# A change to a kernel

A Trainium2 kernel in raw Bass. Each change is traced through the code before it is run; then its result is given, and at the end why.

## The inputs

From the reference program:

~~~python
kernel_name = 'mk_adaln_d2_jaxref_r8_d1f6f8'
~~~

The reference program's inputs, by name, type and shape:

~~~text
L0_attn_x: float32 [16, 512, 128]
L0_attn_in_proj_w: float32 [128, 512]
L0_attn_conv_w: float32 [4, 1, 256]
L0_attn_conv_b: float32 [256]
L0_attn_x_proj_w: float32 [256, 48]
L0_attn_dt_proj_w: float32 [16, 256]
L0_attn_dt_proj_b: float32 [256]
L0_attn_A_log: float32 [256, 16]
L0_attn_D: float32 [256]
L0_attn_out_proj_w: float32 [256, 128]
L0_ffn_gate_w: float32 [8, 128]
L0_ffn_w1: float32 [8, 128, 512]
L0_ffn_b1: float32 [8, 512]
L0_ffn_w2: float32 [8, 512, 128]
L0_ffn_b2: float32 [8, 128]
L0_c: float32 [16, 128]
L0_wmod: float32 [128, 768]
L1_attn_Wq: float32 [128, 16, 64]
L1_attn_Wk: float32 [128, 16, 64]
L1_attn_Wv: float32 [128, 16, 64]
L1_attn_Wo: float32 [16, 64, 128]
L1_attn_proj: float32 [64, 64]
L1_attn_W1: float32 [128, 512]
L1_attn_b1: float32 [512]
L1_attn_W2: float32 [512, 128]
L1_attn_b2: float32 [128]
L1_attn_ln1_g: float32 [128]
L1_attn_ln1_b: float32 [128]
L1_attn_ln2_g: float32 [128]
L1_attn_ln2_b: float32 [128]
L1_ffn_gate_w: float32 [16, 128]
L1_ffn_w1: float32 [16, 64, 128]
L1_ffn_w2: float32 [16, 128, 64]
L1_ffn_sfc1: float32 [256, 128]
L1_ffn_sfc2: float32 [256, 128]
L1_ffn_sfc3: float32 [128, 256]
L1_c: float32 [16, 128]
L1_wmod: float32 [128, 768]
~~~

## The kernel

This version passes the check below. Parts that the changes do not touch are left out, as marked.

~~~python
from contextlib import ExitStack
import concourse.bass as bass
from concourse import mybir
F32 = mybir.dt.float32
F32R = mybir.dt.float32r
BF16 = mybir.dt.bfloat16
U32 = mybir.dt.uint32
ALU = mybir.AluOpType
ACT = mybir.ActivationFunctionType
AX = mybir.AxisListType
RMAX = bass.bass_isa.ReduceOp.max
P = 128
NB, T, D = 16, 512, 128
J = T // P
# ... lines 15 to 21 left out
FC = FF // P
# ... lines 23 to 28 left out
SC = 256 // P
# ... lines 30 to 36 left out
    at, where = 0, {}
# ... lines 38 to 42 left out
ONCE, ONCE_N = columns([("wmod0", 6 * D), ("wmod1", 6 * D), ("c0", NB), ("c1", NB),
                        ("wkT", HD), ("wqT", HD), ("proj", P)])
ONE, ONE_N = columns([("inw", 2 * DI), ("convw", G * TAPS), ("convb", G), ("xw", G * P), ("dtw", DI),
                      ("dtb", G), ("alog", G * NS), ("dskip", G), ("outw", G * D), ("gate", E0),
                      ("b1", E0 * FC), ("w2", E0 * FF), ("b2", J * D), ("wk", HD)])
TWO, TWO_N = columns([("wq", HD), ("mw1", E1 * HE), ("s1", SC * P), ("s2", SC * P), ("w1", FF),
# ... lines 49 to 54 left out
        self.sem, self.per = sem, per
# ... lines 56 to 59 left out
        self.eng, self.step_of, self.n, self.batch = eng, signal, 0, None
    def begin(self, batch):
        assert self.n in (0, self.step_of.per), (self.n, self.step_of.per)
        self.n, self.batch = 0, batch
    def step(self, ins):
        self.n += 1
        ins.then_inc(self.step_of.sem, 1)
        self.eng.wait_ge(*self.step_of(self.batch, self.n))
class Norm:
    def __init__(self, sb, sig, name, eps, xh=None):
# ... lines 70 to 75 left out
        self.sums, self.stats, self.veps, self.rstd, self.xhat, self.turned, self.out = (
            sig(name + "_" + n, 1) for n in ("sums", "stats", "veps", "rstd", "xhat", "turned", "out"))
def hold(eng, passed):
    eng.sem_inc(passed, 1)
def norm_dve(dve, ln, src, it, passed):
    norm_stats(dve, ln, src, it, passed)
    norm_apply(dve, ln, src, it)
# ... lines 83 to 92 left out
def norm_apply(dve, ln, src, it):
    dve.wait_ge(*ln.rstd(it, 1))
    for j in range(J):
        last = dve.tensor_scalar(ln.xh[:, j, :], src[:, j, :], ln.mv[:, j, 0:1], ln.rs[:, j:j + 1],
                                 ALU.subtract, ALU.mult)
    last.then_inc(ln.xhat.sem, 1)
# ... lines 99 to 104 left out
def norm_pe(pe, ln, ps, ident, it):
    pe.wait_ge(*ln.xhat(it, 1))
    for j in range(J):
        last = pe.transpose(ps[:, j * P:(j + 1) * P], ln.xh[:, j, :], ident)
    last.then_inc(ln.turned.sem, 1)
# ... lines 110 to 113 left out
def mid(ap, n):
    return ap.unsqueeze(1).to_broadcast([ap.shape[0], n, ap.shape[1]])
def inner(ap, m):
    return ap.unsqueeze(2).to_broadcast([ap.shape[0], ap.shape[1], m])
def adaln_depth2(nc, x, keep, once, one, up1, two, pick16, pickd, out):
    ctx = ExitStack()
    with ctx:
# ... lines 121 to 128 left out
        def sig(name, per):
            return Signal(sem(name), per)
        def sbuf(stack):
            def sb(name, shape, dt=F32):
                return stack.enter_context(nc.sbuf_tensor(name, shape, dt))
# ... lines 134 to 136 left out
        gate_rows = nc.dram_tensor("gate_rows", (4, NB, D), F32, kind="Internal").ap()
# ... lines 138 to 143 left out
        ident, iota, wv = (keep_sb[:, KEEP[n][0]:KEEP[n][0] + KEEP[n][1]] for n in ("ident", "iota", "wv"))
        modc = kept("modc", [P, 2, NB, 4])
# ... lines 146 to 150 left out
        banks = [ctx.enter_context(nc.psum_tensor(f"bank{n}", [P, T], F32))[:, :] for n in range(2)]
        pair = ctx.enter_context(nc.psum_tensor("banks23", [P, 2, T], F32))
        banks += [pair[:, n, :] for n in range(2)]
        banks += [ctx.enter_context(nc.psum_tensor(f"bank{n}", [P, T], F32))[:, :] for n in range(4, 8)]
# ... lines 155 to 262 left out
            S = sb("S", [P, T], BF16)
# ... lines 264 to 294 left out
            x2 = sb("x2", [P, J, D])
# ... lines 296 to 370 left out
            def batch_at(s, off):
                if not isinstance(s, int):
                    return s + off if off >= 0 else s - (-off)
                return s + off if 0 <= s + off < NB else None
            def roles(s):
                return tuple(batch_at(s, off) for off in (YES, BEF, NOW, NXT))
# ... lines 377 to 506 left out
                        act.activation(gT[:, :], bank1("gates")[:, 0:P], ACT.Copy).then_inc(gT_ok.sem, 1)
# ... lines 508 to 962 left out
                    def gates(b):
                        dve.wait_ge(*lexp(b, 1))
                        dve.wait_ge(*fsum(b, 0))
                        cB.step(dve.tensor_reduce(esum[:, :], ex[:, :, :], AX.X, ALU.add))
                        cB.step(dve.reciprocal(erec[:, :], esum[:, :]))
                        dve.wait_ge(*gturn(b, 0))
                        dve.tensor_tensor(gp[:, :, 0:E0], oh[:, :, :], inner(erec[:, :], E0),
                                          ALU.mult).then_inc(gw.sem, 1)
# ... lines 971 to 1084 left out
def sweep_two(nc, ctx, sem, sig, sbuf, banks, pair, ident, iota, wv, pq_dram, modc, ones, half, mxrun, nmx, two, pickd,
              gate_rows, x2_dram, h3_dram, kv_dram, out_v):
    with ExitStack() as part:
        sb = sbuf(part)
        two_sb = sb("two_sb", [P, TWO_N])
        def V2(name):
            at, n = TWO[name]
            return two_sb[:, at:at + n]
        b1c, b2r, g1, be1, g2, be2, gatew = (V2(n) for n in ("b1", "b2", "g1", "be1", "g2", "be2", "gate"))
# ... lines 1094 to 1106 left out
        h3 = sb("h3", [P, T])
        h3h = sb("h3h", [P, T], F32R)
        h3l = sb("h3l", [P, T], F32R)
# ... lines 1110 to 1123 left out
        at = sb("at", [P, 2, T])
        aT = sb("aT", [P, 2, T])
        o1T = sb("o1T", [P, T])
# ... lines 1127 to 1133 stand in the diff
        ee = sb("ee", [P, 2, T])
        hE = sb("hE", [P, FC, T])
        t6 = sb("t6", [P, J, D])
        x3 = sb("x3", [P, J, D])
        hT4 = sb("hT4", [P, T])
        h4h = sb("h4h", [P, T], F32R)
        h4l = sb("h4l", [P, T], F32R)
# ... lines 1141 to 1150 left out
        dT = sb("dT", [3 * 32, T], BF16)
        dR = sb("dR", [3 * 32, T])
        dRb = sb("dRb", [3 * 32, T], BF16)
        NX = MC + SC
        th = sb("th", [P, 2, T])
        sl = sb("sl", [P, 2, T])
        hm = sb("hm", [P, NX, T])
        fo = sb("fo", [P, J, D])
# ... lines 1159 to 1166 stand in the diff
         wo_ok, chainC) = (sig(n, p) for n, p in (
             ("sf", 1), ("hsb", 1), ("vsps", 2), ("evs_ok", 2), ("kvps", 2), ("kvb_ok", 1), ("qps", M), ("qd", M), ("qsq", M),
             ("qss", M), ("qu", M), ("qe", M), ("qt", M), ("qT_ok", M), ("num", M), ("rd_ok", M), ("at_ok", M),
             ("att", M), ("aT_ok", M), ("wo_ok", M), ("chainC", 2 * M)))
# ... lines 1171 to 1228 stand in the diff
                sp.dma_start(two_sb[:, :], two).then_inc(w_in, 16)
                sp.dma_start(pick[:, :, :], pickd).then_inc(w_in, 16)
                sp.dma_start(pq[:, :], pq_dram).then_inc(w_in, 16)
                def load_keys(c):
                    sp.wait_ge(*qd(c, 0))
                    sp.dma_start(h3[:, :], h3_dram[c]).then_inc(h3_in.sem, 16)
# ... lines 1235 to 1261 stand in the diff
                act.wait_ge(w_in, 48)
                for first in range(0, SPLIT_N, T):
# ... lines 1264 to 1270 stand in the diff
                    act.activation(h3h[:, :], h3[:, :], ACT.Copy).then_inc(h3_high.sem, 1)
                def square(m, c):
                    act.wait_ge(*qps(c, m + 1))
                    act.wait_ge(*qss(c, m - 1 if m >= 2 else 0))
                    act.activation(qsqb[:, m % 2, :], bankC(f"q{m}")[:, :], ACT.Square).then_inc(qsq.sem, 1)
# ... lines 1276 to 1278 left out
                def keys(c):
                    act.wait_ge(*kv_in(c, 16))
                    act.wait_ge(*kvb_ok(c, 0))
                    act.activation(sfac[:, :], kvl[:, HD + PR:], ACT.Exp, bias=nmx[:, 0:1]).then_inc(sf.sem, 1)
                    for s in range(2):
                        act.wait_ge(*vsps(c, s + 1))
                        act.activation(evs[:, s * T:(s + 1) * T], bankC(f"vs{s}")[:, :], ACT.Copy,
                                       scale=EPS_FEAT).then_inc(evs_ok.sem, 1)
# ... lines 1287 to 1295 left out
                def first_norm(d):
                    act.wait_ge(*L5.turned(d, 1))
                    act.wait_ge(*w2ps(d, 0))
                    act.activation(o1T[:, :], bankD("turn5")[:, :], ACT.Identity, scale=g1, bias=be1)\
                       .then_inc(L5.out.sem, 1)
                    act.wait_ge(*L5.out(d, 1))
                    act.activation(o1h[:, :], o1T[:, :], ACT.Copy).then_inc(o1_high.sem, 1)
# ... lines 1303 to 1327 stand in the diff
                    act.wait_ge(*xps(d, q + 1))
# ... lines 1329 to 1364 stand in the diff
                pool.memset(kvb[:, :, :], 0.0).then_inc(init, 1)
# ... lines 1366 to 1377 stand in the diff
                        norm_pool(pool, L6, half, d, passed)
                        pool.wait_ge(*L6.xhat(d, 1))
# ... lines 1380 to 1401 stand in the diff
                        w = halves("wq", s * T, T)
                    else:
# ... lines 1404 to 1422 stand in the diff
                                             wv[:, pr * P:(pr + 1) * P], start=True, stop=True)
                        last.then_inc(kvps.sem, 1)
                def residual(c):
                    pe.wait_ge(*L5.xhat(c, 0))
# ... lines 1427 to 1434 stand in the diff
                                            uq[:, m % 2, k * P:(k + 1) * P], ident)
                    last.then_inc(qt.sem, 1)
                def numerators(m, c):
                    s = m % 2
                    pe.wait_ge(*qT_ok(c, m + 1))
                    pe.wait_ge(*kvb_ok(c, 1))
                    pe.wait_ge(*at_ok(c, m))
                    for k in range(4):
                        at_k = (k % 2) * 2 * HW
# ... lines 1444 to 1451 stand in the diff
                                            at[:, m % 2, k * P:(k + 1) * P], ident)
                    last.then_inc(att.sem, 1)
                def output(m, c):
                    j, s = divmod(m, 2)
                    pe.wait_ge(*aT_ok(c, m + 1))
                    for k in range(4):
                        last = pe.matmul(banks[4][:, j * D:(j + 1) * D], aT[:, m % 2, k * P:(k + 1) * P],
# ... lines 1459 to 1473 stand in the diff
                            pe.matmul(banks[7][:, j * D:(j + 1) * D], o1T[:, j * P:(j + 1) * P], ident,
                                      start=False, stop=False, skip_group_check=True)
                    pe.wait_ge(*he(d, f + 1))
                    for j in range(J):
                        last = pe.matmul(banks[7][:, j * D:(j + 1) * D], hE[:, f, j * P:(j + 1) * P],
# ... lines 1479 to 1506 stand in the diff
                        pe.wait_ge(*d_mid(d, 1))
# ... lines 1508 to 1575 stand in the diff
                dve.wait_ge(w_in, 48)
                for n, first in enumerate(range(0, SPLIT_N, T)):
                    dve.wait_ge(w_high, n + 1)
                    dve.tensor_tensor(low[:, first:first + T], two_sb[:, first:first + T], high[:, first:first + T].bitcast(F32), ALU.subtract)\
# ... lines 1580 to 1585 left out
                cC, cD = Chain(dve, chainC), Chain(dve, chainD)
                attn = banks[4][:, :].rearrange("p (j d) -> p j d", j=J)
                ffn = banks[7][:, :].rearrange("p (j d) -> p j d", j=J)
                def low_half(low_part, x, high_half, high_ok, low_ok, it):
                    dve.wait_ge(*high_ok(it, 1))
                    dve.tensor_tensor(low_part[:, :], x[:, :], high_half[:, :].bitcast(F32), ALU.subtract)\
                       .then_inc(low_ok.sem, 1)
                def sum_keys(c):
                    dve.wait_ge(*h3_in(c, 16))
                    dve.wait_ge(*hsb(c, 0))
                    dve.tensor_reduce(hsum[:, :], h3[:, :], AX.X, ALU.add).then_inc(hsum_ok.sem, 1)
                    dve.wait_ge(*hsum_ok(c, 1))
                    dve.wait_ge(*vsps(c, 0))
                    dve.tensor_scalar(hsB[:, :], ones[:, :], hsum[:, 0:1], None, ALU.mult).then_inc(hsb.sem, 1)
# ... lines 1600 to 1611 left out
                def keys(c):
# ... lines 1613 to 1630 left out
                def quotient(m, c):
# ... lines 1632 to 1638 left out
                    dve.tensor_tensor(at[:, m % 2, :].rearrange("p (b h k) -> p b h k", b=2, h=4),
                                      heads[:, :, :, 0:DH], rds.unsqueeze(3).to_broadcast([P, 2, 4, DH]),
                                      ALU.mult).then_inc(at_ok.sem, 1)
# ... lines 1642 to 1650 stand in the diff
                def gates(d):
                    lg = bankD("lg")[:, 0:J * E1].rearrange("p (j e) -> p j e", j=J)
                    dve.wait_ge(*lg_ok(d, 1))
# ... lines 1654 to 1674 left out
                    dve.tensor_tensor(disp[:, :, :, 0:E1], oh1[:, :, :].unsqueeze(2).to_broadcast([P, J, 3, E1]),
                                      oh2[:, :, :].unsqueeze(2).to_broadcast([P, J, 3, E1]), ALU.add)\
                       .then_inc(disp_ok.sem, 1)
                def split_dispatch(d):
                    w = bankD("dT")
                    dve.wait_ge(*dT_ok(d, 1))
# ... lines 1681 to 1686 stand in the diff
                    dve.wait_ge(*th_ok(d, q + 1))
                    dve.wait_ge(*hm_ok(d, q - 1 if q >= 2 else 0))
                    dve.scalar_tensor_tensor(sl[:, q % 2, :], th[:, q % 2, :], 1.0, bankD(f"x{q}")[:, :],
                                             ALU.add, ALU.mult).then_inc(sl_ok.sem, 1)
                    dve.wait_ge(*sl_ok(d, q + 1))
                    dve.wait_ge(*yps(d, q + 1))
                    if q == 0:
# ... lines 1694 to 1752 stand in the diff
    import numpy as np
    import concourse.bacc as _bacc
    from concourse.bass_utils import run_bass_kernel_spmd as _run
    A = {k: np.asarray(v) for k, v in inputs.items()}
    def pack(where, width, parts):
        w = np.zeros((P, width), np.float32)
        for name, (first, n) in where.items():
# ... lines 1760 to 1764 left out
    def chunks(a, n):
# ... lines 1766 to 1771 left out
    ident = np.eye(P, dtype=np.float32)
# ... lines 1773 to 1799 left out
    two = pack(TWO, TWO_N, {
# ... lines 1801 to 1803 left out
        "be1": A["L1_attn_ln1_b"][:, None], "g2": np.tile(A["L1_attn_ln2_g"], (P, 1)),
        "be2": np.tile(A["L1_attn_ln2_b"], (P, 1)), "gate": A["L1_ffn_gate_w"].T,
# ... lines 1806 to 1820 left out
~~~

## The check

Each version is built for the chip and then run in the instruction-level simulator with its race detector on. The run must end, and the outputs must be finite and agree with the reference within bounds. A version can fail by a data race, a semaphore race, a deadlock, NaN or inf, wrong values, a read of memory that it has not written, or a refusal by the build. The simulator fills memory that was never written with NaN and refuses most reads of bytes that still belong to an earlier tile.

## Change 1, to the kernel above

~~~diff
--- before.py
+++ after.py
@@ -1127,7 +1127,9 @@
         o1h = sb("o1h", [P, T], F32R)
         o1l = sb("o1l", [P, T], F32R)
         x2 = sb("x2s", [P, J, D])
-        gab = sb("gab", [P, 2, D])
+        gab = sb("gab", [P, D])
+        gab2 = sb("gab2", [P, D])
+        nb1 = sb("nb1", [P, FC])
         gg = sb("gg", [P, D])
         gbe = sb("gbe", [P, D])
         vb = sb("vb", [P, 2, T])
@@ -1159,8 +1161,8 @@
         ob = sb("ob", [P, J, D])
         w_in, init, nmx_ok, passed, w_high, w_low = (
             sem(n) for n in ("w2_in", "init2", "nmx_ok", "passed2", "w_high", "w_low"))
-        h3_in, kv_in, x2_in, gab_in, res_out = (sig(n, 16) for n in ("h3_in", "kv_in", "x2_in", "gab_in", "res_out"))
-        gab_in.per = 32
+        h3_in, kv_in, x2_in, gab_in, gab2_in, res_out = (
+            sig(n, 16) for n in ("h3_in", "kv_in", "x2_in", "gab_in", "gab2_in", "res_out"))
         L5, L6, L7 = (Norm(sb, sig, n, e) for n, e in (("n5", EPS_ENC), ("n6", EPS_ENC), ("n7", EPS_MOD)))
         M = 2 * J
         (sf, hsb, vsps, evs_ok, kvps, kvb_ok, qps, qd, qsq, qss, qu, qe, qt, qT_ok, num, rd_ok, at_ok, att, aT_ok,
@@ -1171,58 +1173,72 @@
         hsum_ok, h3_high, h3_low, o1_high, o1_low, h4_high, h4_low, d_mid, d_rem, d_remb, d_low = (
             sig(n, 1) for n in ("hsum_ok", "h3_high", "h3_low", "o1_high", "o1_low", "h4_high", "h4_low", "d_mid", "d_rem",
                                 "d_remb", "d_low"))
-        (w1ps, vb_ok, ee_ok, em_ok, he, w2ps, gg_ok, t6a, t6b, x3_ok, lg_ok, gidx, gd_ok, gex_ok, disp_ok, dtp, dT_ok,
+        (w1ps, vb_ok, ee_ok, he, w2ps, gg_ok, t6a, t6b, x3_ok, x3_kept, lg_ok, gidx, gd_ok, gex_ok, disp_ok, dtp, dT_ok,
          xps, yps, th_ok, sl_ok, hm_ok, mo, fin, ob_ok, chainD) = (sig(n, p) for n, p in (
-             ("w1ps", FC), ("vb_ok", FC), ("ee_ok", FC), ("em_ok", FC), ("he", FC), ("w2ps", 1), ("gg_ok", 1), ("t6a", 1),
-             ("t6b", 1), ("x3_ok", 1), ("lg_ok", 1), ("gidx", 1), ("gd_ok", 1), ("gex_ok", 1), ("disp_ok", 1),
+             ("w1ps", FC), ("vb_ok", FC), ("ee_ok", FC), ("he", FC), ("w2ps", 1), ("gg_ok", 1), ("t6a", 1),
+             ("t6b", 1), ("x3_ok", 1), ("x3_kept", 1), ("lg_ok", 1), ("gidx", 1), ("gd_ok", 1), ("gex_ok", 1), ("disp_ok", 1),
              ("dtp", 1), ("dT_ok", 1), ("xps", NX), ("yps", NX), ("th_ok", NX), ("sl_ok", NX), ("hm_ok", NX),
              ("mo", 1), ("fin", 1), ("ob_ok", 1), ("chainD", 8)))
-        ringC = [("vs0", evs_ok, 1), ("vs1", evs_ok, 2), ("kv0", kvb_ok, 1), ("kv1", kvb_ok, 1)]
-        for t in range(M + 3):
-            if t < M:
-                ringC += [(f"q{t}", qsq, t + 1), (f"d{t}", qu, t + 1)]
-            if 1 <= t <= M:
-                ringC += [(f"t{t - 1}", qT_ok, t)]
-            if t >= 3:
-                ringC += [(f"a{t - 3}", aT_ok, t - 2)]
-        ringD = [("turn5", L5.out, 1)] + [(f"w{f}", vb_ok, f + 1) for f in range(FC)]
-        ringD += [("turn7", L7.out, 1), ("lg", gidx, 1)]
-        for q in range(NX):
-            if q == SC:
-                ringD += [("dT", d_rem, 1)]
-            ringD += [(f"x{q}", sl_ok, q + 1), (f"y{q}", hm_ok, q + 1)]
-        def make_ring(uses, first, size):
-            place = {name: n for n, (name, _, _) in enumerate(uses)}
+        SLOTS = M + 4
+        ATT, FEED, MOE, KEYS = 0, -1, -2, 1
+        XQ = {q + 1: q for q in range(NX)}
+        DOWN = {7: (0, 1), 8: (2, 3), 9: (4, 5), 10: (6, 7), 11: (8, 9)}
+        WF = {f + 1: f for f in range(FC)}
+        WD = {f + 2: f for f in range(FC)}
+        HALVES, NORM7 = 9, 10
+        def at_slot(slot, lag):
+            return slot - lag if 0 <= slot - lag < M else None
+        orderC, orderD = [], [("turn5", FEED, L5.out, 1), ("lg", MOE, gidx, 1)]
+        for slot in range(SLOTS):
+            if slot < M:
+                orderC += [(f"q{slot}", ATT, qsq, slot + 1), (f"d{slot}", ATT, qu, slot + 1)]
+            if at_slot(slot, 1) is not None:
+                orderC += [(f"t{slot - 1}", ATT, qT_ok, slot)]
+            if at_slot(slot, 3) is not None:
+                orderC += [(f"a{slot - 3}", ATT, aT_ok, slot - 2)]
+            if slot == HALVES:
+                orderC += [("vs0", KEYS, evs_ok, 1), ("vs1", KEYS, evs_ok, 2)]
+            if slot == HALVES + 1:
+                orderC += [("kv0", KEYS, kvb_ok, 1), ("kv1", KEYS, kvb_ok, 1)]
+            if slot == NORM7:
+                orderD += [("turn7", FEED, L7.out, 1)]
+            if slot in XQ:
+                q = XQ[slot]
+                orderD += [(f"x{q}", MOE, sl_ok, q + 1), (f"y{q}", MOE, hm_ok, q + 1)]
+            if slot in WF:
+                orderD += [(f"w{WF[slot]}", FEED, vb_ok, WF[slot] + 1)]
+            if slot == 1:
+                orderD += [("dT", MOE, d_rem, 1)]
+        def batch_at(s, off):
+            if not isinstance(s, int):
+                return s + off if off >= 0 else s - (-off)
+            return s + off if 0 <= s + off < NB else None
+        def make_ring(order, first, size):
+            place = {name: n for n, (name, _, _, _) in enumerate(order)}
             def bank(name):
                 return banks[first + place[name] % size]
-            def free(pe, name, b):
-                n = place[name]
-                if n >= size:
-                    _, done, count = uses[n - size]
-                    pe.wait_ge(*done(b, count))
-                else:
-                    back = max(k for k in range(len(uses)) if k % size == n % size)
-                    _, done, _ = uses[back]
-                    pe.wait_ge(*done(b, 0))
+            def free(pe, name, s):
+                at = place[name]
+                same = [u for n, u in enumerate(order) if n % size == at % size]
+                mine = [u for n, u in enumerate(order) if n % size == at % size and n < at]
+                for back, uses in ((0, mine), (1, same), (2, same)):
+                    for _, off, done, count in reversed(uses):
+                        batch = batch_at(s, off - back)
+                        if batch is not None:
+                            pe.wait_ge(*done(batch, count))
+                            return
             return bank, free
-        bankC, freeC = make_ring(ringC, 0, 2)
-        bankD, freeD = make_ring(ringD, 5, 2)
-        SLOTS = M + 4
-        def at_slot(slot, lag):
-            return slot - lag if 0 <= slot - lag < M else None
-        XQ = {7: (0, 1), 8: (2, 3), 9: (4, 5), 10: (6, 7), 11: (8, 9)}
-        DOWN = {8: (0, 1), 9: (2, 3), 10: (4, 5), 11: (6, 7)}
-        NORM7, GATES, DISPATCH, HALVES = 6, 7, 8, 9
-        WF = {1: (0, 1), 2: (2, 3)}
-        WD = {2: (0, 1), 3: (2, 3)}
+        bankC, freeC = make_ring(orderC, 0, 2)
+        bankD, freeD = make_ring(orderD, 5, 2)
+        def roles(s):
+            return tuple(batch_at(s, off) for off in (ATT, FEED, MOE, KEYS))
         def sweep(eng, step):
-            step(None, None, 0)
-            step(0, None, 1)
-            step(1, 0, 2)
-            with nc.Fori(2, NB - 1, engines=[eng.engine], hint_back_edge=True) as i:
-                step(i, i - 1, i + 1)
-            step(NB - 1, NB - 2, None)
-            step(None, NB - 1, None)
+            for s in range(-1, 3):
+                step(s)
+            with nc.Fori(3, NB - 1, engines=[eng.engine], hint_back_edge=True) as i:
+                step(i)
+            for s in range(NB - 1, NB + 2):
+                step(s)
         with nc.Block() as block:
             @block.sync
             def _(sp):
@@ -1235,27 +1251,33 @@
                     sp.wait_ge(*kvb_ok(c, 0))
                     sp.dma_start(kvl[:, :], kv_dram[c]).then_inc(kv_in.sem, 16)
                 def load_feed(d):
-                    sp.wait_ge(*x3_ok(d, 0))
+                    sp.wait_ge(*gg_ok(d, 0))
+                    sp.dma_start(gab[:, :], gate_rows[2, d].partition_broadcast(P)).then_inc(gab_in.sem, 16)
+                    sp.wait_ge(*x3_kept(d, 0))
+                    sp.wait_ge(*L7.xhat(d, 0))
                     sp.dma_start(x2[:, :, :].rearrange("p j d -> p (j d)"), x2_dram[d]).then_inc(x2_in.sem, 16)
-                    sp.wait_ge(*fin(d, 0))
-                    for k in range(2):
-                        sp.dma_start(gab[:, k, :], gate_rows[2 + k, d].partition_broadcast(P))\
-                          .then_inc(gab_in.sem, 16)
+                def load_gate(e):
+                    sp.wait_ge(*fin(e, 0))
+                    sp.dma_start(gab2[:, :], gate_rows[3, e].partition_broadcast(P)).then_inc(gab2_in.sem, 16)
                 def store(d):
                     sp.wait_ge(*ob_ok(d, 1))
                     sp.dma_start(out_v[d], ob[:, :, :]).then_inc(res_out.sem, 16)
-                load_keys(0)
-                load_keys(1)
-                load_feed(0)
-                load_keys(2)
-                store(0)
-                with sp.Fori(2, NB - 1) as i:
-                    load_feed(i - 1)
-                    load_keys(i + 1)
-                    store(i - 1)
-                for d in (NB - 2, NB - 1):
-                    load_feed(d)
-                    store(d)
+                def step(s):
+                    c, d, e, n = roles(s)
+                    if d is not None:
+                        load_feed(d)
+                    if e is not None:
+                        load_gate(e)
+                    if n is not None:
+                        load_keys(n)
+                    if e is not None:
+                        store(e)
+                for s in range(-1, 3):
+                    step(s)
+                with sp.Fori(3, NB - 1) as i:
+                    step(i)
+                for s in range(NB - 1, NB + 2):
+                    step(s)
                 sp.wait_ge(*res_out(NB, 0))
             @block.scalar
             def _(act):
@@ -1264,7 +1286,7 @@
                     act.activation(high[:, first:first + T], two_sb[:, first:first + T], ACT.Copy).then_inc(w_high, 1)
                 for first in range(0, HD, T):
                     act.activation(pq_high[:, first:first + T], pq[:, first:first + T], ACT.Copy).then_inc(w_high, 1)
-                act.wait_ge(nmx_ok, 1)
+                act.wait_ge(nmx_ok, 2)
                 def key_halves(c):
                     act.wait_ge(*h3_in(c, 16))
                     act.wait_ge(*qd(c, 0))
@@ -1303,25 +1325,30 @@
                 def elu(f, d):
                     act.wait_ge(*w1ps(d, f + 1))
                     act.wait_ge(*he(d, f - 1 if f >= 2 else 0))
-                    act.activation(vb[:, f % 2, :], bankD(f"w{f}")[:, :], ACT.Identity,
-                                   bias=b1c[:, f:f + 1]).then_inc(vb_ok.sem, 1)
-                    act.wait_ge(*em_ok(d, f + 1))
-                    act.activation(ee[:, f % 2, :], ee[:, f % 2, :], ACT.Exp).then_inc(ee_ok.sem, 1)
+                    act.activation(vb[:, f % 2, :], bankD(f"w{f}")[:, :], ACT.Identity, bias=b1c[:, f:f + 1])
+                    act.activation(ee[:, f % 2, :], bankD(f"w{f}")[:, :], ACT.Relu, scale=-1.0,
+                                   bias=nb1[:, f:f + 1]).then_inc(vb_ok.sem, 1)
+                    act.wait_ge(*vb_ok(d, f + 1))
+                    act.activation(ee[:, f % 2, :], ee[:, f % 2, :], ACT.Exp, scale=-1.0).then_inc(ee_ok.sem, 1)
                 def modulate(d):
                     act.wait_ge(*L7.turned(d, 1))
+                    act.wait_ge(*lg_ok(d, 0))
+                    act.activation(hT4[:, :], bankD("turn7")[:, :], ACT.Identity, scale=modc[:, 1, d, 3:4],
+                                   bias=modc[:, 1, d, 2:3]).then_inc(L7.out.sem, 1)
+                def feed_half(d):
+                    act.wait_ge(*L7.out(d, 1))
+                    act.wait_ge(*h4_low(d, 0))
                     act.wait_ge(*xps(d, 0))
                     act.wait_ge(*yps(d, 0))
-                    act.activation(hT4[:, :], bankD("turn7")[:, :], ACT.Identity, scale=modc[:, 1, d, 3:4],
-                                   bias=modc[:, 1, d, 2:3]).then_inc(L7.out.sem, 1)
-                    act.wait_ge(*L7.out(d, 1))
                     act.activation(h4h[:, :], hT4[:, :], ACT.Copy).then_inc(h4_high.sem, 1)
-                def gates(d):
-                    act.wait_ge(*gd_ok(d, 1))
+                def gates(e):
+                    act.wait_ge(*gd_ok(e, 1))
                     act.activation(gex[:, :], gd[:, :], ACT.Exp).then_inc(gex_ok.sem, 1)
-                def keep_dispatch(d):
-                    act.wait_ge(*dtp(d, 1))
-                    act.wait_ge(*yps(d, 0))
+                def keep_dispatch(e):
+                    act.wait_ge(*dtp(e, 1))
+                    act.wait_ge(*yps(e, 0))
                     act.activation(dT[:, :], bankD("dT")[0:96, :], ACT.Copy).then_inc(dT_ok.sem, 1)
+                def round_dispatch(d):
                     act.wait_ge(*d_rem(d, 1))
                     act.activation(dRb[64:96, :], dR[64:96, :], ACT.Copy).then_inc(d_remb.sem, 1)
                 def tanh(q, d):
@@ -1329,36 +1356,37 @@
                     act.wait_ge(*sl_ok(d, q - 1 if q >= 2 else 0))
                     act.activation(th[:, q % 2, :], bankD(f"x{q}")[:, :], ACT.Tanh, scale=0.5)\
                        .then_inc(th_ok.sem, 1)
-                def step(c, d, n):
+                def step(s):
+                    c, d, e, n = roles(s)
                     for slot in range(SLOTS):
-                        chunks = XQ.get(slot, ()) if d is not None else ()
+                        if e is not None and slot == 2:
+                            keep_dispatch(e)
+                        if n is not None and slot == HALVES:
+                            key_halves(n)
                         if c is not None and slot < M:
                             square(slot, c)
                         if d is not None and slot == 0:
                             first_norm(d)
-                        for q in chunks[:1]:
-                            tanh(q, d)
+                        if d is not None and slot == NORM7:
+                            modulate(d)
+                        if d is not None and slot == NORM7 + 1:
+                            feed_half(d)
+                        if e is not None and slot in XQ:
+                            tanh(XQ[slot], e)
                         if c is not None and slot < M:
                             feature(slot, c)
-                        if d is not None and slot == GATES:
-                            gates(d)
-                        if d is not None and slot == DISPATCH:
-                            keep_dispatch(d)
                         if c is not None and at_slot(slot, 1) is not None:
                             keep_features(at_slot(slot, 1), c)
-                        if d is not None:
-                            for f in WF.get(slot, ()):
-                                elu(f, d)
-                            if slot == NORM7:
-                                modulate(d)
-                        for q in chunks[1:]:
-                            tanh(q, d)
+                        if e is not None and slot == 0:
+                            gates(e)
+                        if e is not None and slot == 2:
+                            round_dispatch(e)
                         if c is not None and at_slot(slot, 3) is not None:
                             keep_quotient(at_slot(slot, 3), c)
+                        if d is not None and slot in WF:
+                            elu(WF[slot], d)
                         if n is not None and slot == HALVES:
-                            key_halves(n)
-                    if n is not None:
-                        keys(n)
+                            keys(n)
                 sweep(act, step)
             @block.gpsimd
             def _(pool):
@@ -1366,12 +1394,14 @@
                 pool.memset(disp[:, :, :, :], 0.0).then_inc(init, 1)
                 pool.tensor_scalar(nmx[:, :], mxrun[:, :], -1.0, None, ALU.mult).then_inc(nmx_ok, 1)
                 pool.wait_ge(w_in, 48)
-                def step(c, d, n):
+                pool.tensor_scalar(nb1[:, :], b1c, -1.0, None, ALU.mult).then_inc(nmx_ok, 1)
+                def step(s):
+                    c, d, e, n = roles(s)
                     if d is not None:
-                        pool.wait_ge(*gab_in(d, 32))
+                        pool.wait_ge(*gab_in(d, 16))
                         pool.wait_ge(*x3_ok(d, 0))
-                        pool.tensor_tensor(gg[:, :], g2, gab[:, 0, :], ALU.mult)
-                        pool.tensor_tensor(gbe[:, :], be2, gab[:, 0, :], ALU.mult).then_inc(gg_ok.sem, 1)
+                        pool.tensor_tensor(gg[:, :], g2, gab[:, :], ALU.mult)
+                        pool.tensor_tensor(gbe[:, :], be2, gab[:, :], ALU.mult).then_inc(gg_ok.sem, 1)
                         pool.wait_ge(*gg_ok(d, 1))
                         pool.wait_ge(*x2_in(d, 16))
                         pool.tensor_tensor(x2[:, :, :], x2[:, :, :], mid(gbe[:, :], J), ALU.add).then_inc(t6b.sem, 1)
@@ -1380,22 +1410,26 @@
                         pool.tensor_tensor(t6[:, :, :], L6.xh[:, :, :], mid(gg[:, :], J), ALU.mult).then_inc(t6a.sem, 1)
                         pool.wait_ge(*t6a(d, 1))
                         pool.wait_ge(*t6b(d, 1))
-                        pool.wait_ge(*ob_ok(d, 0))
-                        pool.wait_ge(*L7.xhat(d, 0))
-                        pool.tensor_tensor(x3[:, :, :], x2[:, :, :], t6[:, :, :], ALU.add).then_inc(x3_ok.sem, 1)
+                        pool.tensor_tensor(x2[:, :, :], x2[:, :, :], t6[:, :, :], ALU.add).then_inc(x3_ok.sem, 1)
                         norm_pool(pool, L7, half, d, passed)
                     if c is not None:
                         norm_pool(pool, L5, half, c, passed)
+                    if e is not None:
+                        pool.wait_ge(*fin(e, 1))
+                        pool.wait_ge(*x3_kept(e, 1))
+                        pool.wait_ge(*res_out(e, 0))
+                        pool.tensor_tensor(ob[:, :, :], x3[:, :, :], fo[:, :, :], ALU.add).then_inc(ob_ok.sem, 1)
                     if d is not None:
-                        pool.wait_ge(*fin(d, 1))
-                        pool.wait_ge(*res_out(d, 0))
-                        pool.tensor_tensor(ob[:, :, :], x3[:, :, :], fo[:, :, :], ALU.add).then_inc(ob_ok.sem, 1)
+                        pool.wait_ge(*x3_ok(d, 1))
+                        pool.wait_ge(*ob_ok(d, 0))
+                        hold(pool, passed)
+                        pool.tensor_copy(x3[:, :, :], x2[:, :, :]).then_inc(x3_kept.sem, 1)
                 sweep(pool, step)
             @block.tensor
             def _(pe):
                 pe.wait_ge(w_in, 48)
                 pe.wait_ge(w_low, (SPLIT_N + HD) // T)
-                def query(m, c, name):
+                def query(m, c, name, s_at):
                     j, s = divmod(m, 2)
                     done = qps if name == "q" else qd
                     if name == "q":
@@ -1404,19 +1438,19 @@
                         w = pq_high[:, s * T:(s + 1) * T], pq_low[:, s * T:(s + 1) * T]
                     if m == 0:
                         pe.wait_ge(*h3_low(c, 1))
-                    freeC(pe, f"{name}{m}", c)
+                    freeC(pe, f"{name}{m}", s_at)
                     split_product(pe, bankC(f"{name}{m}"), (h3h[:, j * P:(j + 1) * P], h3l[:, j * P:(j + 1) * P]),
                                   w).then_inc(done.sem, 1)
-                def value_sums(c):
+                def value_sums(c, s_at):
                     pe.wait_ge(*hsb(c, 1))
                     for s in range(2):
-                        freeC(pe, f"vs{s}", c)
+                        freeC(pe, f"vs{s}", s_at)
                         pe.matmul(bankC(f"vs{s}")[:, :], hsB[:, :], wv[:, s * T:(s + 1) * T],
                                   start=True, stop=True).then_inc(vsps.sem, 1)
-                def key_values(c):
+                def key_values(c, s_at):
                     pe.wait_ge(*kv_in(c, 16))
                     for s in range(2):
-                        freeC(pe, f"kv{s}", c)
+                        freeC(pe, f"kv{s}", s_at)
                         for r in range(PR // 2):
                             pr = s * (PR // 2) + r
                             last = pe.matmul(bankC(f"kv{s}")[:, r * P:(r + 1) * P], kvl[:, pr * P:(pr + 1) * P],
@@ -1427,8 +1461,8 @@
                     for j in range(J):
                         pe.matmul(banks[4][:, j * D:(j + 1) * D], h3[:, j * P:(j + 1) * P], ident,
                                   start=(j == 0), stop=False, skip_group_check=True)
-                def turn_features(m, c):
-                    freeC(pe, f"t{m}", c)
+                def turn_features(m, c, s_at):
+                    freeC(pe, f"t{m}", s_at)
                     pe.wait_ge(*qe(c, m + 1))
                     for k in range(4):
                         last = pe.transpose(bankC(f"t{m}")[:, k * P:(k + 1) * P],
@@ -1444,8 +1478,8 @@
                         last = pe.matmul(pair[:, k // 2, at_k:at_k + 2 * HW], qT[:, m % 2, k * P:(k + 1) * P],
                                          kvb[:, 4 * s + k, :], start=True, stop=True)
                     last.then_inc(num.sem, 1)
-                def turn_quotient(m, c):
-                    freeC(pe, f"a{m}", c)
+                def turn_quotient(m, c, s_at):
+                    freeC(pe, f"a{m}", s_at)
                     pe.wait_ge(*at_ok(c, m + 1))
                     for k in range(4):
                         last = pe.transpose(bankC(f"a{m}")[:, k * P:(k + 1) * P],
@@ -1459,15 +1493,16 @@
                                          wo[:, 4 * s + k, :], start=False, stop=(s == 1 and k == 3),
                                          skip_group_check=True)
                     last.then_inc(wo_ok.sem, 1)
-                def feed_first(f, d):
+                def feed_first(f, d, s_at):
                     if f == 0:
                         pe.wait_ge(*o1_low(d, 1))
-                    freeD(pe, f"w{f}", d)
+                    freeD(pe, f"w{f}", s_at)
                     split_product(pe, bankD(f"w{f}"), halves("w1", f * P, P), (o1h[:, :], o1l[:, :]))\
                         .then_inc(w1ps.sem, 1)
-                def feed_second(f, d):
+                def feed_second(f, d, moe):
                     if f == 0:
-                        pe.wait_ge(*fin(d, 0))
+                        if moe is not None:
+                            pe.wait_ge(*fin(moe, 0))
                         pe.matmul(banks[7][:, :], ones[0:1, :], b2r[0:1, :], start=True, stop=False,
                                   skip_group_check=True)
                         for j in range(J):
@@ -1479,28 +1514,28 @@
                                          w2[:, f, :], start=False, stop=(f == FC - 1), skip_group_check=True)
                     if f == FC - 1:
                         last.then_inc(w2ps.sem, 1)
-                def logits(d):
-                    freeD(pe, "lg", d)
+                def logits(d, s_at):
+                    freeD(pe, "lg", s_at)
                     pe.wait_ge(*L7.out(d, 1))
                     for j in range(J):
                         last = pe.matmul(bankD("lg")[:, j * E1:(j + 1) * E1], hT4[:, j * P:(j + 1) * P], gatew,
                                          start=True, stop=True)
                     last.then_inc(lg_ok.sem, 1)
-                def turn_dispatch(d):
-                    freeD(pe, "dT", d)
+                def turn_dispatch(d, s_at):
+                    freeD(pe, "dT", s_at)
                     pe.wait_ge(*disp_ok(d, 1))
                     for j in range(J):
                         last = pe.transpose(bankD("dT")[0:96, j * P:(j + 1) * P],
                                             disp[:, j, :, :].rearrange("p k e -> p (k e)"), ident)
                     last.then_inc(dtp.sem, 1)
-                def hidden(q, d):
+                def hidden(q, d, s_at):
                     w = halves("s1", q * P, P) if q < SC else halves("mw1", (q - SC) * P, P)
                     if q == 0:
                         pe.wait_ge(*h4_low(d, 1))
-                    freeD(pe, f"x{q}", d)
+                    freeD(pe, f"x{q}", s_at)
                     split_product(pe, bankD(f"x{q}"), w, (h4h[:, :], h4l[:, :])).then_inc(xps.sem, 1)
-                def factor(q, d):
-                    freeD(pe, f"y{q}", d)
+                def factor(q, d, s_at):
+                    freeD(pe, f"y{q}", s_at)
                     if q < SC:
                         last = split_product(pe, bankD(f"y{q}"), halves("s2", q * P, P), (h4h[:, :], h4l[:, :]))
                     else:
@@ -1508,68 +1543,63 @@
                         pe.wait_ge(*d_low(d, 1))
                         last = pe.matmul(bankD(f"y{q}"), pick[:, q - SC, :], dT[:, :], start=True, stop=True)
                     last.then_inc(yps.sem, 1)
-                def down(q, d):
+                def down(q, d, feed):
                     w = s3w[:, q, :] if q < SC else mw2[:, q - SC, :]
                     if q == 0:
-                        pe.wait_ge(*L6.xhat(d, 1))
+                        if feed is not None:
+                            pe.wait_ge(*L6.xhat(feed, 1))
+                        pe.wait_ge(*fin(d, 0))
                     pe.wait_ge(*hm_ok(d, q + 1))
                     for j in range(J):
                         last = pe.matmul(banks[7][:, j * D:(j + 1) * D], hm[:, q, j * P:(j + 1) * P], w,
                                          start=(q == 0 and j == 0), stop=(q == NX - 1), skip_group_check=True)
                     if q == NX - 1:
                         last.then_inc(mo.sem, 1)
-                def step(c, d, n):
+                def step(s):
+                    c, d, e, n = roles(s)
                     for slot in range(SLOTS):
-                        chunks = XQ.get(slot, ()) if d is not None else ()
                         if c is not None and slot < M:
-                            query(slot, c, "q")
-                        if d is not None and slot == 0:
-                            freeD(pe, "turn5", d)
-                            norm_pe(pe, L5, bankD("turn5"), ident, d)
-                        for q in chunks[:1]:
-                            hidden(q, d)
-                        if c is not None and slot >= M:
+                            query(slot, c, "q", s)
+                        if slot == 0:
+                            if d is not None:
+                                freeD(pe, "turn5", s)
+                                norm_pe(pe, L5, bankD("turn5"), ident, d)
+                            if e is not None:
+                                logits(e, s)
+                        if c is not None and at_slot(slot, 4) is not None:
                             output(at_slot(slot, 4), c)
                         if c is not None and slot < M:
-                            query(slot, c, "d")
+                            query(slot, c, "d", s)
                         if c is not None and slot == 3:
                             residual(c)
-                        if c is not None and 4 <= slot < M:
-                            output(at_slot(slot, 4), c)
-                        if d is not None:
-                            for f in WF.get(slot, ()):
-                                feed_first(f, d)
-                            for q in DOWN.get(slot, ()):
-                                down(q, d)
+                        if d is not None and slot == NORM7:
+                            freeD(pe, "turn7", s)
+                            norm_pe(pe, L7, bankD("turn7"), ident, d)
+                        if e is not None and slot in XQ:
+                            hidden(XQ[slot], e, s)
                         if c is not None and at_slot(slot, 1) is not None:
-                            turn_features(at_slot(slot, 1), c)
-                        if d is not None and slot == NORM7:
-                            freeD(pe, "turn7", d)
-                            norm_pe(pe, L7, bankD("turn7"), ident, d)
-                        for q in chunks[:1]:
-                            factor(q, d)
-                        for q in chunks[1:]:
-                            hidden(q, d)
+                            turn_features(at_slot(slot, 1), c, s)
+                        if e is not None and slot in XQ:
+                            factor(XQ[slot], e, s)
                         if c is not None and at_slot(slot, 2) is not None:
                             numerators(at_slot(slot, 2), c)
-                        for q in chunks[1:]:
-                            factor(q, d)
+                        if c is not None and at_slot(slot, 3) is not None:
+                            turn_quotient(at_slot(slot, 3), c, s)
                         if d is not None:
-                            for f in WD.get(slot, ()):
-                                feed_second(f, d)
-                        if c is not None and at_slot(slot, 3) is not None:
-                            turn_quotient(at_slot(slot, 3), c)
-                        if d is not None:
-                            if slot == NORM7:
-                                logits(d)
-                            if slot == DISPATCH - 1:
-                                turn_dispatch(d)
-                    if n is not None:
-                        value_sums(n)
-                        key_values(n)
-                    if d is not None:
-                        down(NX - 2, d)
-                        down(NX - 1, d)
+                            if slot in WF:
+                                feed_first(WF[slot], d, s)
+                            if slot in WD:
+                                feed_second(WD[slot], d, e)
+                        if e is not None:
+                            if slot == 1:
+                                turn_dispatch(e, s)
+                            for q in DOWN.get(slot, ()):
+                                down(q, e, d)
+                        if n is not None:
+                            if slot == HALVES:
+                                value_sums(n, s)
+                            if slot == HALVES + 1:
+                                key_values(n, s)
                 sweep(pe, step)
             @block.vector
             def _(dve):
@@ -1642,9 +1672,6 @@
                 def elu(f, d):
                     if f == 0:
                         dve.wait_ge(*w2ps(d, 0))
-                    dve.wait_ge(*vb_ok(d, f + 1))
-                    dve.wait_ge(*he(d, f - 1 if f >= 2 else 0))
-                    dve.tensor_scalar(ee[:, f % 2, :], vb[:, f % 2, :], 0.0, None, ALU.min).then_inc(em_ok.sem, 1)
                     dve.wait_ge(*ee_ok(d, f + 1))
                     dve.scalar_tensor_tensor(hE[:, f, :], ee[:, f % 2, :], -1.0, vb[:, f % 2, :],
                                              ALU.add, ALU.max).then_inc(he.sem, 1)
@@ -1681,6 +1708,7 @@
                     dve.tensor_tensor(dT[32:64, :], w[32:64, :], dT[32:64, :], ALU.subtract).then_inc(d_mid.sem, 1)
                     dve.wait_ge(*d_low(d, 0))
                     dve.tensor_tensor(dR[64:96, :], w[64:96, :], dT[64:96, :], ALU.subtract).then_inc(d_rem.sem, 1)
+                def low_dispatch(d):
                     dve.wait_ge(*d_remb(d, 1))
                     dve.tensor_tensor(dT[64:96, :], dR[64:96, :], dRb[64:96, :], ALU.subtract).then_inc(d_low.sem, 1)
                 def silu(q, d):
@@ -1694,59 +1722,62 @@
                         dve.wait_ge(*mo(d, 0))
                     dve.scalar_tensor_tensor(hm[:, q, :], sl[:, q % 2, :], 0.5, bankD(f"y{q}")[:, :],
                                              ALU.mult, ALU.mult).then_inc(hm_ok.sem, 1)
-                def step(c, d, n):
+                def step(s):
+                    c, d, e, n = roles(s)
                     cC.begin(c)
-                    cD.begin(d)
+                    cD.begin(e)
                     for slot in range(SLOTS):
-                        chunks = XQ.get(slot, ()) if d is not None else ()
+                        if e is not None and slot == 2:
+                            split_dispatch(e)
+                        if e is not None and slot == 3:
+                            low_dispatch(e)
+                        if n is not None and slot == HALVES:
+                            dve.wait_ge(*qd(n, 0))
+                            low_half(h3l, h3, h3h, h3_high, h3_low, n)
+                            sum_keys(n)
                         if c is not None and slot < M:
                             exponent(slot, c)
                         if d is not None and slot == 0:
                             dve.wait_ge(*w1ps(d, 0))
                             low_half(o1l, o1T, o1h, o1_high, o1_low, d)
-                        if c is not None and slot == SLOTS - 1:
-                            dve.wait_ge(*wo_ok(c, M))
-                            dve.wait_ge(*L5.turned(c, 0))
-                            norm_stats(dve, L5, attn, c, passed)
-                        if d is not None and slot == GATES:
-                            gates(d)
-                        if d is not None and slot == DISPATCH:
-                            split_dispatch(d)
-                        for q in chunks[:1]:
-                            silu(q, d)
-                        if c is not None and slot == SLOTS - 1:
-                            norm_apply(dve, L5, attn, c)
+                        if e is not None and slot == 0:
+                            gates(e)
                         if d is not None:
-                            for f in WF.get(slot, ()):
-                                elu(f, d)
-                            if slot == 4:
+                            if slot == 6:
                                 dve.wait_ge(*w2ps(d, 1))
                                 dve.wait_ge(*t6a(d, 0))
                                 norm_stats(dve, L6, ffn, d, passed)
+                            if slot == 7:
+                                norm_apply(dve, L6, ffn, d)
+                            if slot == NORM7 + 1:
+                                dve.wait_ge(*yps(d, 0))
+                                low_half(h4l, hT4, h4h, h4_high, h4_low, d)
+                            if slot in WD:
+                                elu(WD[slot], d)
+                        if e is not None and slot in XQ:
+                            silu(XQ[slot], e)
                         if c is not None and at_slot(slot, 2) is not None:
                             quotient(at_slot(slot, 2), c)
-                        for q in chunks[1:]:
-                            silu(q, d)
                         if d is not None:
-                            if slot == 4:
-                                norm_apply(dve, L6, ffn, d)
-                            if slot == 5:
+                            if slot == 8:
                                 dve.wait_ge(*x3_ok(d, 1))
                                 dve.wait_ge(*L7.turned(d, 0))
-                                norm_dve(dve, L7, x3, d, passed)
-                            if slot == NORM7:
-                                dve.wait_ge(*yps(d, 0))
-                                low_half(h4l, hT4, h4h, h4_high, h4_low, d)
-                        if n is not None and slot == HALVES:
-                            dve.wait_ge(*qd(n, 0))
-                            low_half(h3l, h3, h3h, h3_high, h3_low, n)
-                            sum_keys(n)
+                                norm_stats(dve, L7, x2, d, passed)
+                            if slot == 9:
+                                norm_apply(dve, L7, x2, d)
+                    if c is not None:
+                        dve.wait_ge(*wo_ok(c, M))
+                        dve.wait_ge(*L5.turned(c, 0))
+                        norm_stats(dve, L5, attn, c, passed)
                     if n is not None:
                         keys(n)
-                    if d is not None:
-                        dve.wait_ge(*mo(d, 1))
-                        dve.wait_ge(*ob_ok(d, 0))
-                        dve.tensor_tensor(fo[:, :, :], ffn, mid(gab[:, 1, :], J), ALU.mult).then_inc(fin.sem, 1)
+                    if c is not None:
+                        norm_apply(dve, L5, attn, c)
+                    if e is not None:
+                        dve.wait_ge(*mo(e, 1))
+                        dve.wait_ge(*ob_ok(e, 0))
+                        dve.wait_ge(*gab2_in(e, 16))
+                        dve.tensor_tensor(fo[:, :, :], ffn, mid(gab2[:, :], J), ALU.mult).then_inc(fin.sem, 1)
                 sweep(dve, step)
 def kernel(**inputs):
     import ml_dtypes
~~~

### Trace

1. The diff, hunk by hunk.
- Buffers: `gab` goes from [P,2,D] to [P,D], and `gab2` and `nb1` are new.
- Signals: `gab2_in` and `x3_kept` are added, `em_ok` goes, and `gab_in.per` is 16.
- Rings: `orderC`/`orderD` carry a role offset per use, over banks 0-1 and 5-6. `sweep` now has roles c=s, d=s-1, e=s-2, n=s+1 for s=-1..NB+1.
- SP: `load_feed` is split, with `load_gate(e)` and `store(e)`.
- ACT: `elu` uses Relu and Exp, `modulate`/`feed_half` and `keep_dispatch`/`round_dispatch` are split, and `keys(n)` moves into slot 9.
- Pool: `nb1` is made, x3 is built in place in `x2`, and `x3_kept` marks a copy.
- PE and DVE: slots are rearranged, and gates, dispatch and MoE move to batch e.

2. Constants. J=4, so M=8 and SLOTS=12. The old `WF` covers f 0..3, so FC=4. The old `XQ` with the two tail `down` calls gives NX=10. `XQ` covers slots 1..10, `DOWN` slots 7..11 with q 0..9, `WF` slots 1..4 and `WD` slots 2..5. Every chunk is run once.

3. Roles at the ends. s=-1 gives n=0 only; s=0 gives c=0, n=1; s=1 adds d=0; s=2 adds e=0. The loop runs i=3..14, with n at most 15. s=15 gives c=15, d=14, e=13; s=16 gives d=15, e=14; s=17 gives e=15. Each batch meets each role once.

4. Does PE issue bank uses in `orderD` order? Numbered: turn5 0, lg 1, x0 2, y0 3, w0 4, dT 5, x1 6, y1 7, w1 8, x2 9, y2 10, w2 11, x3 12, y3 13, w3 14, x4 15 up to y8 24, turn7 25, x9 26, y9 27. PE in slot 1 runs hidden, factor, feed_first, turn_dispatch; in slot 10 it runs turn7, hidden, factor. The orders agree, and 28 is even, so the bank parity carries over between steps.

5. `free` at the edges. turn5 at s=2 finds nothing earlier in its step. With back=1, x9 has no batch, so w3 with `batch_at(2,-2)=0` gives `vb_ok(0,4)`. lg at s=2 falls to turn7, `L7.out(0,1)`. At i=3 turn5 waits `sl_ok(0,10)`. At s=17, x0 skips turn5 (no batch 16) and takes x9 of batch 14. Each waits for the latest real user, which had itself waited for its predecessor.

6. `orderC`: 36 entries; slot 9 holds a6 30, vs0 31, vs1 32, and slot 10 holds a7 33, kv0 34, kv1 35. PE calls `turn_quotient` before `value_sums` and `key_values`, so the order matches. vs1 needs a6's `aT_ok`, which ACT gives by `keep_quotient(6)` before `keys(n)` in slot 9. a7 needs `evs_ok(n,1)`, from that same `keys`. kv1 needs a7 drained, in ACT slot 10. The next q0 waits `kvb_ok` of batch s. No cycle here.

7. Can slot 9 lock? ACT starts with `key_halves(n)`, waiting on `h3_in`; SP's load waits `qd(n,0)`, met by d7 in slot 7, and its earlier loads need only the previous step's results. DVE starts with `low_half` and `sum_keys`, giving `hsb`. PE then reaches `value_sums` needing at_ok(7) and hm_ok(6), both from earlier DVE slots. ACT's wait on `vsps` is met.

8. Dispatch chain. DVE gates in slot 0 need lg (PE slot 0) and ACT gates (slot 0). PE slot 1 turns dT once `hm_ok(e,1)` has come from silu 0. ACT slot 2 opens with `keep_dispatch`, DVE slot 2 with `split_dispatch`, then ACT `round_dispatch`, then DVE slot 3 `low_dispatch` before factor(2) needs `d_low`. y1 on dT's bank waits `d_rem`, the last printed bank read. It closes.

9. New ELU. Relu(-w-b1) gives -min(v,0), with `nb1=-b1`; Exp at scale -1 gives exp(min(v,0)); DVE takes max(ee-1, vb). That equals ELU. ACT waits `vb_ok` between writing and re-reading `ee`, and `he(d, f-1)` guards reuse of both halves. The single `vb_ok` rides the second bank read, and the Trainium skill's ScalarE queue is strict FIFO, so the bank is free then. `nb1` is written by Pool after `w_in`, and ACT waits `nmx_ok` 2. PSUM input on ScalarE is legal.

10. Is `hT4` overwritten while DVE still reads it? `modulate(d)` waits only `L7.turned` and `lg_ok(d,0)`, not `h4_low`. But PE's `hidden(0,e)` in slot 1 of that step waits `h4_low(d-1,1)`, and `L7.turned(d)` comes from PE at slot 10, after it. The order holds through PE. `h4h` is rewritten in slot 11 behind `h4_low(d,0)`, `xps(d,0)` and `yps(d,0)`, whose last increments come in PE slot 10.

11. Slot 10: y9 waits turn7's `L7.out`; ACT runs `modulate` before tanh 9, and PE turned batch d before x9. Not a cycle.

12. Bank 7. `feed_second(0,d)` waits `fin(e,0)`, meaning batch e-1 was read. `down(0,e)` waits `L6.xhat(d,1)`, from DVE slot 7 after slot 6 stats; PE stands at slot 7, and `w2ps` came in its slot 5. Pool reaches norm 6 without needing the end of this step. Next step's feed waits that `fin`. The start flag clears the whole bank per the Trainium skill's PSUM page, and only one group is open at a time.

13. `x2`/`x3`. The add into `x2` follows `t6a` and `t6b`. Readers are DVE stats and apply (slots 8-9) and the Pool copy; the reload waits `x3_kept(d,0)` and `L7.xhat(d,0)`. The copy into `x3` waits `ob_ok(d,0)`, so ob of e has read the old x3, and the next ob waits `x3_kept(e,1)`. Pool's ob for e follows L5 norm, whose DVE stats come at the step's end before `fin`. Linear.

14. Gates by DMA. `gab` reloads behind `gg_ok(d,0)`, `gab2` behind `fin(e,0)`, and `fin` waits `gab2_in(e,16)`. Each semaphore has one DMA in flight, and 16 is the full count.

15. `cD.begin(e)` follows the gates' batch. `em_ok` has no printed waiter left. Space grows by about 16 bytes a partition for `nb1`, semaphores by one net; neither total can be formed. The bodies of the DVE gates and keys are left out.

16. Weighing: no fault emerged on any printed path. The riskiest access is the rewrite of `hT4` in `modulate`, closed by PE's `pe.wait_ge(*h4_low(d, 1))` ahead of `norm_pe` for L7. The forecast is a pass, with the unseen helper lines as the remaining doubt.

Verdict before the run: it passes the check (chance of passing: 82 in 100).

### Result

The version passed the check. It also gave the right result on a Trainium2 chip.

## Why change 1 passed

A near version failed with a data race:

~~~text
RaceCondition: Single-core race (core 0)
READ(x3) without proper synchronization with prior op WRITE(x3) which is Pool instruction #607, but this READ is only synchronized with Pool instructions through #606.
Prior Instruction I-8848 :  PL TensorCopy out=[dt.float32@x3_set:[[512, 128], [1, 512]]] in=[dt.float32@x2s_set:[[512, 128], [1, 512]]]  update:S[x3_kept]++1
Current Instruction I-8851 :  PL TensorTensor wait:S[res_out]>=240 out=[dt.float32@ob_set:[[512, 128], [1, 512]]] in=[dt.float32@x3_set:[[512, 128], [1, 512]], dt.float32@fo_set:[[512, 128], [1, 512]]] op=AluOpType.add  update:S[ob_ok]++1
~~~

From that version to this one:

~~~diff
--- before.py
+++ after.py
@@ -1417,4 +1417,5 @@
                     if e is not None:
                         pool.wait_ge(*fin(e, 1))
+                        pool.wait_ge(*x3_kept(e, 1))
                         pool.wait_ge(*res_out(e, 0))
                         pool.tensor_tensor(ob[:, :, :], x3[:, :, :], fo[:, :, :], ALU.add).then_inc(ob_ok.sem, 1)
~~~

The weakest place is `x3`. Pool's `pool.tensor_copy(x3[:, :, :], x2[:, :, :])` for batch d ends one step, and in the next step Pool reads `x3` into `ob` for that batch as e. Issue order on Pool is no proof here: the checker's message demands a wait, and the one line that differs, `pool.wait_ge(*x3_kept(e, 1))`, supplies it.

In most steps a longer path orders the pair as well. `load_feed(d)` has SP wait `x3_kept(d, 0)` before reloading `x2`, and Pool waits `x2_in(d, 16)` before it reaches `ob`. That path needs a feed batch. At s=17 only e=15 remains, so there is no `load_feed` and no d block on Pool, and the added wait alone is left.

The near message fits exactly. `res_out>=240` is 15 stores of 16, so the reader is the `ob` of e=15. I-8848, the copy with `update:S[x3_kept]++1`, is Pool #607, and I-8851 is synchronized only through #606.

The rule comes from the message. The GPSIMD page warns that consecutive Pool instructions are no barrier where a different core wrote the partitions; both operands here have 128 partitions, and harm on a chip from the near version is not run.

The trace in hindsight. The forecast was right. Step 13 decided it by quoting "the next ob waits `x3_kept(e,1)`", though it did not show that at s=17 this is the only order. Step 16 ranked `hT4` first, while the near run broke at `x3`.

Step 10 is false in "`h4_low(d,0)`, `xps(d,0)` and `yps(d,0)`, whose last increments come in PE slot 10": that holds for `xps` and `yps`, but `h4_low` is incremented by DVE's `low_half` in slot 11 of the step before.

Steps 8 and 15 met left-out lines in the DVE `gates`. The pass settles the doubt over unseen helper lines for this check.

To carry over. When a software pipeline carries a buffer from one step to the next on one Pool queue, check the last drain step separately: a wait that came indirectly through the next batch's load is gone there, so a wait or an explicit drain that covers the write is needed.
